# A change to a kernel

A Trainium2 kernel in raw Bass. Each change is traced through the code before it is run; then its result is given, and at the end why.

## The inputs

From the reference program:

~~~python
kernel_name = 'mk_adj_preln_d1_adj_r2_568cc6'
_drawn_inputs = setup_inputs
def setup_inputs(seed: int=0):
    np.random.seed(seed)
    _w = jnp.asarray
    def _rec_inputs():
        import jax
        import jax.numpy as jnp
        _gk = jax.random.key(seed)
        x = 7.22e-05 + 1 * jax.random.normal(jax.random.fold_in(_gk, 1), (4096, 256), jnp.float32)
        _a = jax.random.bernoulli(jax.random.fold_in(_gk, 2), 0.000488281, (4096, 4096))
        _a = jnp.logical_or(_a, jnp.eye(4096, dtype=bool))
        _af = _a.astype(jnp.float32)
        _af = _af * jax.random.uniform(jax.random.fold_in(_gk, 3), (4096, 4096), jnp.float32, 0.05, 1)
        adj = _af
        return (x, adj)
    x, adj = _rec_inputs()
    def _L0_gnn_setup():
        import jax, jax.numpy as jnp
        import numpy as np
        N = 8192
        F_IN = 256
        F_OUT = 256
        key = jax.random.key(seed)
        k = jax.random.split(key, 6)
        h = jax.random.normal(k[0], (N, F_IN), dtype=jnp.float32)
        adj = jax.random.uniform(k[1], (N, N), dtype=jnp.float32)
        W_neigh = jax.random.normal(k[2], (F_OUT, F_IN), dtype=jnp.float32) * (1.0 / np.sqrt(F_IN))
        b_neigh = jax.random.normal(k[3], (F_OUT,), dtype=jnp.float32) * 0.01
        W_self = jax.random.normal(k[4], (F_OUT, F_IN), dtype=jnp.float32) * (1.0 / np.sqrt(F_IN))
        b_self = jax.random.normal(k[5], (F_OUT,), dtype=jnp.float32) * 0.01
        return {'h': h, 'adj': adj, 'W_neigh': W_neigh, 'b_neigh': b_neigh, 'W_self': W_self, 'b_self': b_self}
    _L0_gnn_all = _L0_gnn_setup()
    _L0_gnn_in = {k: v for k, v in _L0_gnn_all.items() if k in ('W_neigh', 'b_neigh', 'W_self', 'b_self')}
    del _L0_gnn_all
    return {'x': x, 'adj': adj, 'L0_gnn_W_neigh': _L0_gnn_in['W_neigh'], 'L0_gnn_b_neigh': _L0_gnn_in['b_neigh'], 'L0_gnn_W_self': _L0_gnn_in['W_self'], 'L0_gnn_b_self': _L0_gnn_in['b_self']}
def setup_inputs(seed=0):
    import zlib
    import numpy as np
    out = dict(_drawn_inputs(seed))
    spreads = {}
    factors = {'L0_gnn_b_neigh': 8.0, 'L0_gnn_b_self': 8.0}
    for name, (base, spread) in spreads.items():
        noise = np.random.default_rng([zlib.crc32(name.encode()), seed]).standard_normal(out[name].shape)
        drawn = base * np.exp(spread * noise) if base else spread * noise
        out[name] = jnp.asarray(drawn.astype(out[name].dtype))
    for name, factor in factors.items():
        out[name] = (out[name] * factor).astype(out[name].dtype)
    return out
~~~

## The kernel

This version passes the check below. Parts that the changes do not touch are left out, as marked.

~~~python
from contextlib import ExitStack
import concourse.bass as bass
from concourse import mybir
P = 128
ALU = mybir.AluOpType
ACT = mybir.ActivationFunctionType
AX = mybir.AxisListType
F32 = mybir.dt.float32
# ... lines 9 to 18 stand in the diff
    KC = F // P
    R = UI * P
    S = Q * U
    assert U * UJ == T and Q * UI == T and F == 2 * P and Q % 2 == 0 and Q == 8 and U == 16
    order = [(s % 2, s // 2) for s in range(2 * U - 4)] + [(q, u) for q in range(2) for u in range(U - 2, U)]
# ... lines 24 to 42 stand in the diff
        def sem(name):
            return ctx.enter_context(nc.semaphore(name))
# ... lines 45 to 55 stand in the diff
        p_lo = sb("p_lo", [P, KC, R], F32R)
# ... lines 57 to 71 stand in the diff
        rstd = sb("rstd", [P, T])
# ... lines 73 to 86 stand in the diff
        s_hi0 = sem("first_half_unit_hi")
        s_lo0 = sem("first_half_unit_lo")
        s_zero = sem("ident_zeroed")
        s_ident = sem("ident_ready")
        s_fold = sem("fold_step_done")
        s_quarter = sem("in_quarter_ready")
        s_flipped = sem("sums_flipped")
        s_part = sem("part_sums_ready")
# ... lines 95 to 97 left out
        s_bsum = sem("b_sum_ready")
        s_stats = sem("stats_done")
        s_mv = sem("mv_done")
        s_rstd = sem("rstd_step_done")
        s_minus = sem("minus_means_ready")
        s_norm = sem("norm_ready")
        s_h = sem("h_pair_ready")
        s_hhi = sem("h_hi_ready")
        s_hlo = sem("h_lo_ready")
        s_hi = sem("adj_hi_ready")
        s_lo = sem("adj_lo_ready")
        s_add = sem("unit_added")
        s_dadd = [sem(f"unit_added_by_dma{q}") for q in range(2)]
        s_used = sem("adj_unit_used")
        s_half = sem("first_feature_half_complete")
        s_phi = sem("p_hi_ready")
        s_plo = sem("p_lo_ready")
        s_again = sem("h_again_ready")
        s_turned = sem("h_turned")
        s_hthi = sem("ht_hi_ready")
        s_htlo = sem("ht_lo_ready")
# ... lines 119 to 125 stand in the diff
        s_rdeg = sem("rdeg_ready")
        s_weighed = sem("weighed")
        s_joined = sem("rows_joined")
        s_relu = sem("relu_ready")
        s_final = sem("rows_final")
        s_last = sem("last_rows_joined")
        s_tail = [sem(f"last_rows_final{b}") for b in range(UI)]
        s_out = sem("out_stored")
        MAIN = [[0, 1], [2, 3]]
        SMALL = [4, 5]
        TURNED = [6, 7]
        SUMMED = 7
        TAIL = [4, 5, 0, 1]
        block = ctx.enter_context(nc.Block())
        @block.sync
        def _(sp):
            def load_x(p):
# ... lines 143 to 176 stand in the diff
                    sp.dma_start(w_raw[:, :, 1, :], ws).then_inc(s_w, 16)
                if s == 13:
                    sp.dma_start(b_raw[:, 0, :], bn.broadcast_to([P, F])).then_inc(s_b, 16)
                    sp.dma_start(b_raw[:, 1, :], bs.broadcast_to([P, F])).then_inc(s_b, 16)
# ... lines 181 to 215 stand in the diff
            def make_fold():
                nc.gpsimd.memset(fold[:, :], 0.0).then_inc(s_fold, 1)
                for n, d in enumerate(range(-96, 128, 32)):
                    pool.wait_ge(s_fold, n + 1)
                    nc.gpsimd.affine_select(out=fold[:, :], in_=fold[:, :], compare_op=ALU.not_equal, fill=1.0,
                                            base=d, pattern=[[-1, P]], channel_multiplier=1).then_inc(s_fold, 1)
            def add_bias(q):
                pool.wait_ge(s_owned, q + 1)
                if q == 0:
                    pool.wait_ge(s_bsum, 1)
                nc.gpsimd.tensor_tensor(own[:, :, :], own[:, :, :], b_sum[:, :, :].broadcast_to([P, UI, F]), ALU.add) \
                  .then_inc(s_ownb, 1)
            def add_x(q):
                rows = slice(q * UI, (q + 1) * UI)
                pool.wait_ge(s_relu, q + 1)
                nc.gpsimd.tensor_tensor(x_sb[:, rows, :], x_sb[:, rows, :], own[:, :, :], ALU.add).then_inc(s_final, 1)
            nc.gpsimd.memset(ident[:, :], 0.0).then_inc(s_zero, 1)
# ... lines 233 to 253 stand in the diff
                        add_bias(q)
# ... lines 255 to 296 stand in the diff
                for k in range(KC):
                    act.wait_ge(s_turned, 2 * q + k + 1)
                    nc.scalar.activation(ht_hi[:, k, :], banks[:, TURNED[k], :], ACT.Copy).then_inc(s_hthi, 1)
            def take_own(q):
# ... lines 301 to 303 left out
                nc.scalar.activation(own[:, 0:2, :], banks[:, SMALL[0], :].rearrange("p (t f) -> p t f", t=2), ACT.Copy)
                nc.scalar.activation(own[:, 2:4, :], banks[:, SMALL[1], :].rearrange("p (t f) -> p t f", t=2), ACT.Copy) \
                  .then_inc(s_owned, 1)
            def product_high(q):
                if q >= 1:
                    act.wait_ge(s_weighed, 2 * q)
                for k in range(KC):
                    if k == 0:
                        act.wait_ge(s_half, q + 1)
                    else:
                        act.wait_ge(s_used, last_unit[q] + 1)
                    nc.scalar.activation(p_hi[:, k, :], banks[:, MAIN[q % 2][k], :], ACT.Copy).then_inc(s_phi, 1)
# ... lines 316 to 323 stand in the diff
                split_unit(s)
                for p in range(1, PAIRS):
                    if s == make_at[p]:
# ... lines 327 to 338 stand in the diff
                        take_own(q)
                    if s == product_at[q]:
                        product_high(q)
# ... lines 342 to 353 stand in the diff
                for t in tiles:
                    last = nc.vector.bn_stats(stats[:, t, :], x_sb[:, t, :])
                last.then_inc(s_stats, 1)
                dve.wait_ge(s_stats, need)
                for t in tiles:
                    last = nc.vector.bn_aggr(mv[:, t, :], stats[:, t, :])
                last.then_inc(s_mv, 1)
# ... lines 361 to 372 stand in the diff
            def first_half_unit(a):
                dve.wait_ge(*((s_hi0, 1) if a == 0 else (s_hi, 1)))
                nc.vector.tensor_tensor(adj_lo[:, 0, a, :], adj_raw[:, 0, a, :], adj_hi[:, 0, a, :].bitcast(F32),
                                        ALU.subtract).then_inc(s_lo0 if a == 0 else s_lo, 1)
            def split_h(p):
                dve.wait_ge(s_hhi, p)
                nc.vector.tensor_tensor(h_lo[:, 2 * p:2 * p + 2, :], h_row[:, p % 2, :, :],
                                        h_hi[:, 2 * p:2 * p + 2, :].bitcast(F32), ALU.subtract).then_inc(s_hlo, 1)
            def split_unit(s):
                r = s % RING
# ... lines 383 to 414 stand in the diff
                    dve.wait_ge(s_hthi, 2 * q + k + 1)
                    nc.vector.tensor_tensor(ht_lo[:, k, :], banks[:, TURNED[k], :], ht_hi[:, k, :].bitcast(F32),
                                            ALU.subtract).then_inc(s_htlo, 1)
            def product_low(q):
                for k in range(KC):
                    dve.wait_ge(s_phi, 2 * q + k + 1)
                    nc.vector.tensor_tensor(p_lo[:, k, :], banks[:, MAIN[q % 2][k], :], p_hi[:, k, :].bitcast(F32),
                                            ALU.subtract).then_inc(s_plo, 1)
            def degrees(q):
                dve.wait_ge(s_summed, q + 1)
                if q == 0:
                    dve.wait_ge(s_quarter, 5)
                nc.vector.tensor_tensor(picked[:, :, :], banks[:, SUMMED, 0:R // 32].rearrange("p (t n) -> p t n", n=4),
                                        in_quarter[:, :, :], ALU.mult).then_inc(s_deg, 1)
                dve.wait_ge(s_deg, 3 * q + 1)
                nc.vector.tensor_reduce(deg[:, 2, :], picked[:, :, :], AX.X, ALU.add).then_inc(s_deg, 1)
                dve.wait_ge(s_deg, 3 * q + 2)
                nc.vector.tensor_scalar(deg[:, 0, :], deg[:, 2, :], DEG_EPS, None, ALU.add).then_inc(s_deg, 1)
                dve.wait_ge(s_deg, 3 * q + 3)
                nc.vector.reciprocal(deg[:, 1, :], deg[:, 0, :]).then_inc(s_rdeg, 1)
            def join_rows(q):
                dve.wait_ge(s_weighed, 2 * q + 2)
                dve.wait_ge(s_ownb, q + 1)
                dve.wait_ge(s_rdeg, q + 1)
                for t in range(UI):
                    last = nc.vector.scalar_tensor_tensor(
# ... lines 441 to 466 stand in the diff
                    split_h(order[s][1])
                split_unit(s)
                for p in range(4, PAIRS):
                    if s == norm_at[p]:
# ... lines 471 to 477 stand in the diff
                    dve.wait_ge(s_b, 32)
                    nc.vector.tensor_tensor(b_sum[:, 0, :], b_raw[:, 0, :], b_raw[:, 1, :], ALU.add).then_inc(s_bsum, 1)
                for q in range(Q):
                    if s == turn_at[q] + 4:
# ... lines 482 to 493 stand in the diff
            dve.wait_ge(s_rdeg, Q)
            for t in range(UI):
# ... lines 496 to 502 stand in the diff
                                               op0=ALU.max, op1=ALU.add).then_inc(s_tail[t], 1)
        @block.tensor
# ... lines 505 to 518 stand in the diff
                done.then_inc(s_used, 1)
# ... lines 520 to 544 stand in the diff
                    pe.wait_ge(s_htlo, 2 * q)
                if q >= 1:
                    pe.wait_ge(s_deg, 3 * q)
                for k in range(KC):
                    for t in range(UI):
                        last = nc.tensor.transpose(banks[:, TURNED[k], t * P:(t + 1) * P],
                                                   h_row[:, t // 2, t % 2, k * P:(k + 1) * P], ident[:, :])
                    last.then_inc(s_turned, 1)
            def small_product(bank, high, low, which, t):
                cols = slice(t * P, (t + 1) * P)
                terms = [(m, w, k) for k in range(KC) for m, w in ((high, w_hi), (high, w_lo), (low, w_hi))]
                for n, (m, w, k) in enumerate(terms):
                    last = nc.tensor.matmul(bank, m[:, k, cols], w[:, k, which, :], start=(n == 0),
                                            stop=(n == len(terms) - 1))
                return last
            def own_product(q):
# ... lines 561 to 565 left out
                for t in range(UI):
                    last = small_product(banks[:, SMALL[t // 2], (t % 2) * F:(t % 2 + 1) * F], ht_hi, ht_lo, 1, t)
                    if t % 2 == 1:
                        last.then_inc(s_own, 1)
            def sum_degrees(q):
                pe.wait_ge(s_part, q + 1)
                pe.wait_ge(s_htlo, 2 * q + 2)
                if q == 0:
                    pe.wait_ge(s_fold, 8)
                else:
                    pe.wait_ge(s_deg, 3 * q)
                nc.tensor.matmul(banks[:, SUMMED, 0:R // 32], fold[:, :], part[:, :], start=True, stop=True) \
                  .then_inc(s_summed, 1)
            def weigh(q):
                pe.wait_ge(s_plo, 2 * q + 2)
                pe.wait_ge(s_owned, q + 1)
                for t in range(UI):
                    last = small_product(banks[:, SMALL[t // 2], (t % 2) * F:(t % 2 + 1) * F], p_hi, p_lo, 0, t)
                    if t % 2 == 1:
                        last.then_inc(s_weighed, 1)
            def weigh_last():
                pe.wait_ge(s_owned, Q)
                for k in range(KC):
                    pe.wait_ge(s_plo, 2 * (Q - 1) + k + 1)
                    for t in range(UI):
                        cols = slice(t * P, (t + 1) * P)
                        for n, (m, w) in enumerate(((p_hi, w_hi), (p_hi, w_lo), (p_lo, w_hi))):
                            last = nc.tensor.matmul(banks[:, TAIL[t], 0:F], m[:, k, cols], w[:, k, 0, :],
                                                    start=(k == 0 and n == 0), stop=(k == KC - 1 and n == 2))
                        if k == KC - 1:
# ... lines 596 to 607 stand in the diff
                    if s == own_at[q]:
                        own_product(q)
                    if s == weigh_at[q]:
# ... lines 611 to 616 stand in the diff
    import concourse.bacc as bacc
    from concourse.bass_utils import run_bass_kernel_spmd
    x, adj, wn, bn, ws, bs = (np.asarray(a) for a in (
        x, adj, L0_gnn_W_neigh, L0_gnn_b_neigh, L0_gnn_W_self, L0_gnn_b_self))
    N, F = x.shape
    T, Q, U = N // P, N // (UI * P), N // (UJ * P)
    def turned_weights(w):
        return w.T.reshape(F // P, P, F).transpose(1, 0, 2)
    arrays = {
        "x_in": x.reshape(T, P, F).transpose(1, 0, 2),
        "adj_in": adj.reshape(Q, UI * P, U, UJ, P).transpose(0, 2, 4, 3, 1),
        "w_neigh": turned_weights(wn),
        "w_self": turned_weights(ws),
        "b_neigh": bn.reshape(1, F),
        "b_self": bs.reshape(1, F),
# ... lines 632 to 636 left out
    args.append(nc.dram_tensor("rows_out", (P, T, F), F32, kind="ExternalOutput").ap())
    gnn_layer(nc, *args)
    result = run_bass_kernel_spmd(nc, [arrays], core_ids=[0])
    rows = result.results[0]["rows_out"]
    return np.ascontiguousarray(rows.transpose(1, 0, 2)).reshape(N, F)
~~~

## The check

Each version is built for the chip and then run in the instruction-level simulator with its race detector on. The run must end, and the outputs must be finite and agree with the reference within bounds. A version can fail by a data race, a semaphore race, a deadlock, NaN or inf, wrong values, a read of memory that it has not written, or a refusal by the build. The simulator fills memory that was never written with NaN and refuses most reads of bytes that still belong to an earlier tile.

## Change 1, to the kernel above

~~~diff
--- before.py
+++ after.py
@@ -9,10 +9,11 @@
 F32R = mybir.dt.float32r
 LN_EPS = 1e-5
 DEG_EPS = 1e-5
+RAW = 6
 RING = 4
 UJ = 2
 UI = 4
-WARM = 9
+WARM = 34
 def gnn_layer(nc, x, adj, wn, ws, bn, bs, out):
     _, T, F = x.shape
     Q, U, _, _, _ = adj.shape
@@ -24,19 +25,23 @@
     order += [(s // U, s % U) for s in range(2 * U, S)]
     last_unit = [max(s for s in range(S) if order[s][0] == q) for q in range(Q)]
     PAIRS = T // 2
-    by_dma = [(0, 0), (1, 0)] + [(1 - u % 2, u) for u in range(1, U - 3)]
+    by_dma = [(0, u) for u in (0, 1, 3, 5, 7, 9, 11)] + [(1, u) for u in (0, 1, 2, 4, 6, 8, 10)]
+    dma_from = [5, 8, 11, 15, 18, 22, 25, 28, 30, 33, 35, 38, 40, 43]
     by_vector = [order[s] not in by_dma for s in range(S)]
     vector_added = [sum(by_vector[:s + 1]) for s in range(S)]
     first_added = [min(s for s in range(S) if order[s][0] == q and by_vector[s]) for q in range(Q)]
-    turn_at = [32, 43, 53, 62] + [16 * q + 8 for q in range(4, Q)]
-    own_at = [36, 47, 57, 66] + [16 * q + 11 for q in range(4, Q)]
-    weigh_at = [38, 49, 59, 68] + [16 * (q + 1) + 2 for q in range(4, Q)]
+    turn_at = [32, 44, 58, 68, 78] + [16 * q + 8 for q in range(5, Q)]
+    own_at = [36, 48, 61, 71, 81] + [16 * q + 11 for q in range(5, Q)]
+    weigh_at = [38, 53, 63, 73, 83] + [16 * (q + 1) + 2 for q in range(5, Q)]
     degrees_at = [w + 1 for w in weigh_at[:-1]]
-    product_at = [31, 42, 52] + [last_unit[q] + 3 for q in range(3, Q)]
+    product_at = [31, 42, 57] + [last_unit[q] + 3 for q in range(3, Q)]
+    fold_at = [30, 33] + [last_unit[q] + 1 for q in range(2, Q - 1)]
+    halves_at = [(32, 35), (50, 51)]
+    flip_at = [37, 52, 55] + [last_unit[q] + 2 for q in range(3, Q - 1)]
+    runs_at = [38, 53, 56] + [last_unit[q] + 3 for q in range(3, Q - 1)]
     norm_at = [0, 0, 1, 2] + [2 * p - 5 for p in range(4, PAIRS)]
     make_at = [0, 2, 3] + [2 * p - 2 for p in range(3, PAIRS - 1)] + [2 * PAIRS - 5]
     split_at = [0, 2, 3] + [2 * p - 1 for p in range(3, PAIRS - 1)] + [2 * PAIRS - 4]
-    sums_at = [38, 45, 54, 64] + last_unit[4:]
     with ExitStack() as ctx:
         def sb(name, shape, dt=F32):
             return ctx.enter_context(nc.sbuf_tensor(name, shape, dt))
@@ -45,11 +50,10 @@
         x_sb = sb("x_sb", [P, T, F])
         h_hi = sb("h_hi", [P, T, F], F32R)
         h_lo = sb("h_lo", [P, T, F], F32R)
-        adj_raw = sb("adj_raw", [P, RING, UJ, R])
+        adj_raw = sb("adj_raw", [P, RAW, UJ, R])
         adj_hi = sb("adj_hi", [P, RING, UJ, R], F32R)
         adj_lo = sb("adj_lo", [P, RING, UJ, R], F32R)
         h_row = sb("h_row", [P, 2, 2, F])
-        w_raw = sb("w_raw", [P, KC, 2, F])
         w_hi = sb("w_hi", [P, KC, 2, F], F32R)
         w_lo = sb("w_lo", [P, KC, 2, F], F32R)
         p_hi = sb("p_hi", [P, KC, R], F32R)
@@ -57,15 +61,14 @@
         ht_hi = sb("ht_hi", [P, KC, R], F32R)
         ht_lo = sb("ht_lo", [P, KC, R], F32R)
         own = sb("own", [P, UI, F])
-        total = sb("total", [P, 3, UJ, R])
+        total = sb("total", [P, 2, UJ, R])
         total_dma = sb("total_dma", [P, 2, UJ, R])
-        sums = sb("sums", [P, R])
+        sums = sb("sums", [P, 2, R])
         fold = sb("fold", [P, P])
         in_quarter = sb("in_quarter", [P, UI, 4])
         part = sb("part", [P, R // 32])
         picked = sb("picked", [P, UI, 4])
         ident = sb("ident", [P, P])
-        b_raw = sb("b_raw", [P, 2, F])
         b_sum = sb("b_sum", [P, 1, F])
         stats = sb("stats", [P, T, 6])
         mv = sb("mv", [P, T, 2])
@@ -73,14 +76,17 @@
         shift = sb("shift", [P, T])
         consts = sb("consts", [P, 3, 2])
         deg = sb("deg", [P, 3, UI])
+        w_raw = own[:, :, :].rearrange("p (k w) f -> p k w f", w=2)
+        b_raw = sums[:, 0, :].rearrange("p (b f) -> p b f", b=2)
         banks = ctx.enter_context(nc.psum_tensor("banks", [P, 8, 512], F32))
         s_x = [sem(f"x_pair_loaded{n}") for n in range(PAIRS)]
         s_x1 = sem("x_second_tile_loaded")
         s_w = sem("w_loaded")
         s_b = sem("b_loaded")
-        s_raw = [sem(f"adj_raw_loaded{r}") for r in range(RING)]
-        s_raw0 = sem("first_half_unit_loaded")
+        s_raw = [sem(f"adj_raw_loaded{r}") for r in range(RAW)]
         s_warm = sem("warm_zeroed")
+        s_var = sem("first_tiles_variances")
+        s_first = sem("first_tiles_offsets")
         s_y = sem("first_tiles_scaled")
         s_hhi0 = sem("first_tiles_h_hi")
         s_hlo0 = sem("first_tile_h_lo")
@@ -119,7 +125,8 @@
         s_own = sem("own_product_done")
         s_owned = sem("own_product_taken")
         s_ownb = sem("own_with_bias")
-        s_both = sem("both_totals_joined")
+        s_folded = sem("total_folded")
+        s_both = sem("dma_half_joined")
         s_sums = sem("degree_sums_joined")
         s_summed = sem("degrees_summed")
         s_deg = sem("degree_step_done")
@@ -143,34 +150,24 @@
                 sp.dma_start(x_sb[:, 2 * p:2 * p + 2, :], x[:, 2 * p:2 * p + 2, :]).then_inc(s_x[p], 16)
             def load_unit(s):
                 q, u = order[s]
-                if s >= RING:
-                    old = s - RING
+                if s >= RAW:
+                    old = s - RAW
                     sp.wait_ge(s_hi, old + 1)
                     sp.wait_ge(s_lo, old + 1)
                     if by_vector[old]:
                         sp.wait_ge(s_add, vector_added[old])
-                sp.dma_start(adj_raw[:, s % RING, :, :], adj[q, u, :, :, :]).then_inc(s_raw[s % RING], 16)
+                sp.dma_start(adj_raw[:, s % RAW, :, :], adj[q, u, :, :, :]).then_inc(s_raw[s % RAW], 16)
             def store_rows(q):
                 rows = slice(q * UI, (q + 1) * UI)
                 sp.wait_ge(s_final, q + 1)
                 sp.dma_start(out[:, rows, :], x_sb[:, rows, :]).then_inc(s_out, 16)
             sp.dma_start(x_sb[:, 0, :], x[:, 0, :]).then_inc(s_x[0], 16)
-            sp.dma_start(adj_raw[:, 0, 0, :], adj[0, 0, :, 0, :]).then_inc(s_raw0, 16)
-            sp.dma_start(x_sb[:, 1, :], x[:, 1, :]).then_inc(s_x1, 16)
-            load_x(1)
-            sp.dma_start(adj_raw[:, 0, 1, :], adj[0, 0, :, 1, :]).then_inc(s_raw[0], 16)
-            load_unit(1)
-            load_unit(2)
-            load_x(2)
-            load_unit(3)
-            load_x(3)
-            for s in range(RING, S):
+            for s in range(S):
                 load_unit(s)
-                if s == RING:
-                    load_x(4)
-                    load_x(5)
-                if s > RING and s % 2 == 0 and s // 2 + 3 < PAIRS:
-                    load_x(s // 2 + 3)
+                if s in (2, 3, 4):
+                    load_x(s)
+                if s >= 7 and s % 2 == 1 and (s + 3) // 2 < PAIRS:
+                    load_x((s + 3) // 2)
                 if s == 9:
                     sp.dma_start(w_raw[:, :, 0, :], wn).then_inc(s_w, 16)
                 if s == 11:
@@ -181,35 +178,29 @@
                 for q in range(Q - 1):
                     if s == weigh_at[q] + 12:
                         store_rows(q)
-            for b in range(2):
+            for b in (3, 0, 1):
                 row = slice((Q - 1) * UI + b, (Q - 1) * UI + b + 1)
                 sp.wait_ge(s_tail[b], 1)
                 sp.dma_start(out[:, row, :], x_sb[:, row, :]).then_inc(s_out, 16)
             sp.wait_ge(s_out, 16 * (Q - 1 + UI))
         @block.gpsimd
         def _(pool):
-            def scale_of(cols, need):
-                pool.wait_ge(s_mv, need)
-                n = cols.stop - cols.start
-                nc.gpsimd.tensor_tensor(rstd[:, cols], mv[:, cols, 1], consts[:, 0, 0:n], ALU.add).then_inc(s_rstd, 1)
-                pool.wait_ge(s_rstd, 2 * need - 1)
-                nc.gpsimd.tensor_tensor(rstd[:, cols], rstd[:, cols], consts[:, 1, 0:n], ALU.pow).then_inc(s_rstd, 1)
-            def shift_of(cols, need, g):
-                pool.wait_ge(s_rstd, 2 * need)
-                pool.wait_ge(s_minus, g + 1)
-                nc.gpsimd.tensor_tensor(shift[:, cols], shift[:, cols], rstd[:, cols], ALU.mult).then_inc(s_norm, 1)
-            def minus_means(cols):
-                nc.gpsimd.tensor_tensor(shift[:, cols], mv[:, cols, 0], consts[:, 2, :], ALU.mult).then_inc(s_minus, 1)
             def norm(p):
                 cols = slice(2 * p, 2 * p + 2)
-                scale_of(cols, p + 2)
-                minus_means(cols)
-                shift_of(cols, p + 2, p)
+                pool.wait_ge(s_mv, p + 2)
+                nc.gpsimd.tensor_tensor(rstd[:, cols], mv[:, cols, 1], consts[:, 0, :], ALU.add).then_inc(s_rstd, 1)
+                pool.wait_ge(s_rstd, 2 * p)
+                nc.gpsimd.tensor_tensor(rstd[:, cols], rstd[:, cols], consts[:, 1, :], ALU.pow).then_inc(s_rstd, 1)
+                nc.gpsimd.tensor_tensor(shift[:, cols], mv[:, cols, 0], consts[:, 2, :], ALU.mult).then_inc(s_minus, 1)
+                pool.wait_ge(s_rstd, 2 * p + 1)
+                pool.wait_ge(s_minus, p - 1)
+                nc.gpsimd.tensor_tensor(shift[:, cols], shift[:, cols], rstd[:, cols], ALU.mult).then_inc(s_norm, 1)
             def add_unit(n):
                 q, u = by_dma[n]
-                pool.wait_ge(s_used, 5 * n // 2 + 2)
-                if n >= 2:
-                    pool.wait_ge(s_dadd[q], 16 * (n // 2))
+                prior = sum(by_dma[m][0] == q for m in range(n))
+                pool.wait_ge(s_used, dma_from[n])
+                if prior >= 1:
+                    pool.wait_ge(s_dadd[q], 16 * prior)
                     pool.dma_start(total_dma[:, q, :, :], adj[q, u, :, :, :], accum_op=ALU.add).then_inc(s_dadd[q], 16)
                 else:
                     pool.dma_start(total_dma[:, q, :, :], adj[q, u, :, :, :]).then_inc(s_dadd[q], 16)
@@ -233,21 +224,21 @@
             for n, value in enumerate((LN_EPS, -0.5, -1.0)):
                 nc.gpsimd.memset(consts[:, n, :], value).then_inc(s_consts, 1)
             pool.wait_ge(s_consts, 3)
-            scale_of(slice(0, 1), 1)
-            scale_of(slice(1, 2), 2)
-            minus_means(slice(0, 2))
-            shift_of(slice(0, 2), 2, 0)
+            for n, cols in enumerate((slice(0, 1), slice(1, 2), slice(2, 4))):
+                pool.wait_ge(s_var, n + 1)
+                nc.gpsimd.tensor_tensor(rstd[:, cols], rstd[:, cols], consts[:, 1, 0:cols.stop - cols.start], ALU.pow) \
+                  .then_inc(s_rstd, 1)
             pool.wait_ge(s_zero, 1)
             nc.gpsimd.affine_select(out=ident[:, :], in_=ident[:, :], compare_op=ALU.not_equal, fill=1.0,
                                     base=0, pattern=[[-1, P]], channel_multiplier=1).then_inc(s_ident, 1)
             for s in range(S):
-                for p in range(1, PAIRS):
+                for p in range(2, PAIRS):
                     if s == norm_at[p]:
                         norm(p)
                 if s == 30:
                     make_fold()
                 for n in range(len(by_dma)):
-                    if s == 5 * n // 2 + 5:
+                    if s == dma_from[n] + 3:
                         add_unit(n)
                 for q in range(Q):
                     if s == own_at[q] + 5 and q < Q - 1:
@@ -255,42 +246,43 @@
                     if s == weigh_at[q] + 7 and q < Q - 1:
                         add_x(q)
             add_bias(Q - 1)
-            row = (Q - 1) * UI
-            pool.wait_ge(s_relu, Q)
-            nc.gpsimd.tensor_tensor(x_sb[:, row, :], x_sb[:, row, :], own[:, 0, :], ALU.add).then_inc(s_tail[0], 1)
+            for t in range(2):
+                row = (Q - 1) * UI + t
+                pool.wait_ge(s_relu, Q + t)
+                nc.gpsimd.tensor_tensor(x_sb[:, row, :], x_sb[:, row, :], own[:, t, :], ALU.add).then_inc(s_tail[t], 1)
         @block.scalar
         def _(act):
             def split_unit(s):
-                r = s % RING
-                act.wait_ge(s_raw[r], 16 * (s // RING + 1))
+                act.wait_ge(s_raw[s % RAW], 16 * (s // RAW + 1))
                 if s >= RING:
                     act.wait_ge(s_used, s - RING + 1)
-                nc.scalar.activation(adj_hi[:, r, :, :], adj_raw[:, r, :, :], ACT.Copy).then_inc(s_hi, 1)
+                nc.scalar.activation(adj_hi[:, s % RING, :, :], adj_raw[:, s % RAW, :, :], ACT.Copy).then_inc(s_hi, 1)
             def normalise(t, slot):
                 return nc.scalar.activation(slot, x_sb[:, t, :], ACT.Relu, bias=shift[:, t:t + 1], scale=rstd[:, t:t + 1])
             def make_h(p):
-                act.wait_ge(s_norm, p + 1)
-                if p >= 2:
+                if p == 1:
+                    act.wait_ge(s_first, 3)
+                else:
+                    act.wait_ge(s_norm, p - 1)
                     act.wait_ge(s_hlo, p - 1)
                 normalise(2 * p, h_row[:, p % 2, 0, :])
                 normalise(2 * p + 1, h_row[:, p % 2, 1, :]).then_inc(s_h, 1)
             def first_split(a):
-                act.wait_ge(s_y, a + 1)
-                nc.scalar.activation(h_hi[:, a, :], h_row[:, 0, a, :], ACT.Relu).then_inc(s_hhi0, 1)
+                act.wait_ge(s_first, a + 1)
+                normalise(a, h_hi[:, a, :]).then_inc(s_hhi0, 1)
             def first_half_unit(a):
-                act.wait_ge(*((s_raw0, 16) if a == 0 else (s_raw[0], 16)))
+                act.wait_ge(s_raw[0], 16)
                 nc.scalar.activation(adj_hi[:, 0, a, :], adj_raw[:, 0, a, :], ACT.Copy).then_inc(s_hi0 if a == 0 else s_hi, 1)
             def split_h(p):
                 act.wait_ge(s_h, p)
                 nc.scalar.activation(h_hi[:, 2 * p:2 * p + 2, :], h_row[:, p % 2, :, :], ACT.Copy).then_inc(s_hhi, 1)
-            def make_h_again(q):
+            def make_h_again(q, t):
                 if q == 0:
                     act.wait_ge(s_hlo, T // 2)
                 else:
                     act.wait_ge(s_turned, 2 * q)
-                for t in range(UI):
-                    last = normalise(q * UI + t, h_row[:, t // 2, t % 2, :])
-                last.then_inc(s_again, 1)
+                normalise(q * UI + t, h_row[:, t // 2, 0, :])
+                normalise(q * UI + t + 1, h_row[:, t // 2, 1, :]).then_inc(s_again, 1)
             def turned_high(q):
                 if q >= 1:
                     act.wait_ge(s_own, 2 * q)
@@ -316,8 +308,11 @@
             def relu(q):
                 act.wait_ge(s_joined, q + 1)
                 nc.scalar.activation(own[:, :, :], own[:, :, :], ACT.Relu).then_inc(s_relu, 1)
+            act.wait_ge(s_warm, 1)
+            nc.scalar.dma_start(x_sb[:, 1, :], x[:, 1, :]).then_inc(s_x1, 16)
+            nc.scalar.dma_start(x_sb[:, 2:4, :], x[:, 2:4, :]).then_inc(s_x[1], 16)
+            first_split(0)
             first_half_unit(0)
-            first_split(0)
             first_half_unit(1)
             first_split(1)
             for s in range(1, S):
@@ -327,12 +322,12 @@
                         make_h(p)
                     if s == split_at[p]:
                         split_h(p)
-                if s == 29:
+                if s == 28:
                     act.wait_ge(s_w, 32)
                     nc.scalar.activation(w_hi[:, :, :, :], w_raw[:, :, :, :], ACT.Copy).then_inc(s_whi, 1)
                 for q in range(Q):
-                    if s == turn_at[q] + 1:
-                        make_h_again(q)
+                    if s in (turn_at[q], turn_at[q] + 1):
+                        make_h_again(q, 2 * (s - turn_at[q]))
                     if s == turn_at[q] + 4:
                         turned_high(q)
                     if s == own_at[q] + 4:
@@ -342,12 +337,12 @@
                     if s == weigh_at[q] + 6:
                         relu(q)
             product_high(Q - 1)
-            act.wait_ge(s_last, 1)
-            nc.scalar.activation(own[:, 0, :], own[:, 0, :], ACT.Relu).then_inc(s_relu, 1)
-            for b in range(2, UI):
-                row = slice((Q - 1) * UI + b, (Q - 1) * UI + b + 1)
-                act.wait_ge(s_tail[b], 1)
-                nc.scalar.dma_start(out[:, row, :], x_sb[:, row, :]).then_inc(s_out, 16)
+            for t in range(2):
+                act.wait_ge(s_last, t + 1)
+                nc.scalar.activation(own[:, t, :], own[:, t, :], ACT.Relu).then_inc(s_relu, 1)
+            act.wait_ge(s_tail[2], 1)
+            row = slice((Q - 1) * UI + 2, (Q - 1) * UI + 3)
+            nc.scalar.dma_start(out[:, row, :], x_sb[:, row, :]).then_inc(s_out, 16)
         @block.vector
         def _(dve):
             def statistics(tiles, need):
@@ -361,12 +356,20 @@
             def pair_statistics(p):
                 dve.wait_ge(s_x[p], 16)
                 statistics((2 * p, 2 * p + 1), p + 2)
+            def first_variances(cols, n):
+                dve.wait_ge(s_mv, n)
+                nc.vector.tensor_scalar(rstd[:, cols], mv[:, cols, 1], LN_EPS, None, ALU.add).then_inc(s_var, 1)
+            def first_offsets(cols, n):
+                dve.wait_ge(s_rstd, n)
+                nc.vector.scalar_tensor_tensor(out=shift[:, cols], in0=mv[:, cols, 0], scalar=-1.0, in1=rstd[:, cols],
+                                               op0=ALU.mult, op1=ALU.mult).then_inc(s_first, 1)
             def first_scaled(t):
-                dve.wait_ge(s_rstd, 2 * t + 2)
+                dve.wait_ge(s_rstd, t + 1)
                 nc.vector.tensor_scalar(h_row[:, 0, t, :], x_sb[:, t, :], mv[:, t, 0:1], rstd[:, t:t + 1],
                                         ALU.subtract, ALU.mult).then_inc(s_y, 1)
             def first_low(t):
                 dve.wait_ge(s_hhi0, t + 1)
+                dve.wait_ge(s_y, t + 1)
                 nc.vector.scalar_tensor_tensor(out=h_lo[:, t, :], in0=h_row[:, 0, t, :], scalar=0.0,
                                                in1=h_hi[:, t, :].bitcast(F32), op0=ALU.max, op1=ALU.subtract) \
                   .then_inc(s_hlo0 if t == 0 else s_hlo, 1)
@@ -383,32 +386,47 @@
                 dve.wait_ge(s_hi, s + 1)
                 if s >= RING:
                     dve.wait_ge(s_used, s - RING + 1)
-                nc.vector.tensor_tensor(adj_lo[:, r, :, :], adj_raw[:, r, :, :], adj_hi[:, r, :, :].bitcast(F32),
+                nc.vector.tensor_tensor(adj_lo[:, r, :, :], adj_raw[:, s % RAW, :, :], adj_hi[:, r, :, :].bitcast(F32),
                                         ALU.subtract).then_inc(s_lo, 1)
             def add_unit(s):
                 q, u = order[s]
                 if s == first_added[q]:
-                    if q >= 3:
-                        dve.wait_ge(s_sums, q - 2)
-                    nc.vector.tensor_copy(total[:, q % 3, :, :], adj_raw[:, s % RING, :, :]).then_inc(s_add, 1)
+                    if q >= 2:
+                        dve.wait_ge(s_folded, q - 1)
+                    nc.vector.tensor_copy(total[:, q % 2, :, :], adj_raw[:, s % RAW, :, :]).then_inc(s_add, 1)
                 else:
                     dve.wait_ge(s_add, vector_added[s] - 1)
-                    nc.vector.tensor_tensor(total[:, q % 3, :, :], total[:, q % 3, :, :], adj_raw[:, s % RING, :, :],
+                    nc.vector.tensor_tensor(total[:, q % 2, :, :], total[:, q % 2, :, :], adj_raw[:, s % RAW, :, :],
                                             ALU.add).then_inc(s_add, 1)
-            def join_sums(q):
+            def fold_sums(q):
                 dve.wait_ge(s_add, vector_added[last_unit[q]])
+                if q == 0:
+                    dve.wait_ge(s_bsum, 1)
+                if q >= 2:
+                    dve.wait_ge(s_flipped, q - 1)
+                nc.vector.tensor_tensor(sums[:, q % 2, :], total[:, q % 2, 0, :], total[:, q % 2, 1, :], ALU.add) \
+                  .then_inc(s_folded, 1)
+            def join_half(q, a):
+                dve.wait_ge(s_dadd[q], 16 * sum(b == q for b, _ in by_dma))
+                if a == 0:
+                    dve.wait_ge(s_folded, q + 1)
+                else:
+                    dve.wait_ge(s_both, 2 * q + 1)
+                nc.vector.tensor_tensor(sums[:, q % 2, :], sums[:, q % 2, :], total_dma[:, q, a, :], ALU.add) \
+                  .then_inc(s_both, 1)
+            def flip_sums(q):
                 if q < 2:
-                    dve.wait_ge(s_dadd[q], 16 * (len(by_dma) // 2))
-                    nc.vector.tensor_tensor(total[:, q % 3, :, :], total[:, q % 3, :, :], total_dma[:, q, :, :], ALU.add) \
-                      .then_inc(s_both, 1)
-                    dve.wait_ge(s_both, q + 1)
-                nc.vector.tensor_tensor(sums[:, :], total[:, q % 3, 0, :], total[:, q % 3, 1, :], ALU.add).then_inc(s_sums, 1)
-                dve.wait_ge(s_sums, q + 1)
-                nc.vector.transpose(total[:, q % 3, 0, :], sums[:, :]).then_inc(s_flipped, 1)
+                    dve.wait_ge(s_both, 2 * q + 2)
+                else:
+                    dve.wait_ge(s_folded, q + 1)
+                if q >= 1:
+                    dve.wait_ge(s_part, q)
+                nc.vector.transpose(total_dma[:, 0, 0, :], sums[:, q % 2, :]).then_inc(s_flipped, 1)
+            def sum_runs(q):
                 dve.wait_ge(s_flipped, q + 1)
                 if q >= 1:
                     dve.wait_ge(s_summed, q)
-                nc.vector.tensor_reduce(part[:, :], total[:, q % 3, 0, :].rearrange("p (c s) -> p c s", s=32), AX.X, ALU.add) \
+                nc.vector.tensor_reduce(part[:, :], total_dma[:, 0, 0, :].rearrange("p (c s) -> p c s", s=32), AX.X, ALU.add) \
                   .then_inc(s_part, 1)
             def turned_low(q):
                 for k in range(KC):
@@ -441,26 +459,32 @@
                         out=own[:, t, :], in0=banks[:, SMALL[t // 2], (t % 2) * F:(t % 2 + 1) * F],
                         scalar=deg[:, 1, t:t + 1], in1=own[:, t, :], op0=ALU.mult, op1=ALU.add)
                 last.then_inc(s_joined, 1)
-            nc.vector.memset(p_hi[:, 0, :].bitcast(F32), 0.0).then_inc(s_warm, 1)
+            nc.vector.memset(p_hi[:, 0, 0:P].bitcast(F32), 0.0).then_inc(s_warm, 1)
             nc.vector.memset(in_quarter[:, :, :], 0.0).then_inc(s_quarter, 1)
             dve.wait_ge(s_quarter, 1)
             for n in range(4):
                 nc.vector.memset(in_quarter[32 * n:32 * n + 32, :, n], 1.0).then_inc(s_quarter, 1)
             dve.wait_ge(s_x[0], 16)
             statistics((0,), 1)
+            first_variances(slice(0, 1), 1)
+            first_offsets(slice(0, 1), 1)
             first_scaled(0)
             dve.wait_ge(s_x1, 16)
             statistics((1,), 2)
+            first_variances(slice(1, 2), 2)
+            first_low(0)
             first_half_unit(0)
-            first_low(0)
+            first_offsets(slice(1, 2), 2)
+            first_scaled(1)
+            first_low(1)
+            first_half_unit(1)
             pair_statistics(1)
-            first_scaled(1)
-            first_half_unit(1)
-            first_low(1)
+            first_variances(slice(2, 4), 3)
             split_unit(1)
+            first_offsets(slice(2, 4), 3)
             pair_statistics(2)
+            split_h(1)
             split_unit(2)
-            split_h(1)
             pair_statistics(3)
             for s in range(3, S):
                 if s < T and (s % 2 == 0 and s < T - 2 or s == T - 3):
@@ -471,7 +495,7 @@
                         pair_statistics(p)
                 if by_vector[s]:
                     add_unit(s)
-                if s == 30:
+                if s == 29:
                     dve.wait_ge(s_whi, 1)
                     nc.vector.tensor_tensor(w_lo[:, :, :, :], w_raw[:, :, :, :], w_hi[:, :, :, :].bitcast(F32),
                                             ALU.subtract).then_inc(s_wlo, 1)
@@ -482,12 +506,24 @@
                         turned_low(q)
                     if s == product_at[q]:
                         product_low(q)
-                    if s == sums_at[q]:
-                        join_sums(q)
+                for q in range(Q - 1):
+                    if s == fold_at[q]:
+                        fold_sums(q)
+                    for a in range(2):
+                        if q < 2 and s == halves_at[q][a]:
+                            join_half(q, a)
+                    if s == flip_at[q]:
+                        flip_sums(q)
+                    if s == runs_at[q]:
+                        sum_runs(q)
+                for q in range(Q):
                     if s == weigh_at[q] + 4:
                         degrees(q)
                     if s == weigh_at[q] + 5:
                         join_rows(q)
+            fold_sums(Q - 1)
+            flip_sums(Q - 1)
+            sum_runs(Q - 1)
             degrees(Q - 1)
             product_low(Q - 1)
             dve.wait_ge(s_ownb, Q)
@@ -496,7 +532,7 @@
                 dve.wait_ge(s_weighed, 2 * (Q - 1) + t + 1)
                 nc.vector.scalar_tensor_tensor(out=own[:, t, :], in0=banks[:, TAIL[t], 0:F], scalar=deg[:, 1, t:t + 1],
                                                in1=own[:, t, :], op0=ALU.mult, op1=ALU.add).then_inc(s_last, 1)
-            for t in range(1, UI):
+            for t in range(2, UI):
                 row = (Q - 1) * UI + t
                 dve.wait_ge(s_last, t + 1)
                 nc.vector.scalar_tensor_tensor(out=x_sb[:, row, :], in0=own[:, t, :], scalar=0.0, in1=x_sb[:, row, :],
@@ -505,14 +541,14 @@
         def _(pe):
             def first_unit():
                 for a in range(UJ):
-                    for stage, (m, part) in enumerate(((h_hi, adj_hi), (h_hi, adj_lo), (h_lo, adj_hi))):
+                    for stage, (m, part) in enumerate(((h_hi, adj_hi), (h_lo, adj_hi), (h_hi, adj_lo))):
                         if stage == 0:
                             pe.wait_ge(*((s_hi0, 1) if a == 0 else (s_hi, 1)))
                             pe.wait_ge(s_hhi0, a + 1)
                         elif stage == 1:
+                            pe.wait_ge(*((s_hlo0, 1) if a == 0 else (s_hlo, 1)))
+                        else:
                             pe.wait_ge(*((s_lo0, 1) if a == 0 else (s_lo, 1)))
-                        else:
-                            pe.wait_ge(*((s_hlo0, 1) if a == 0 else (s_hlo, 1)))
                         for k in range(KC):
                             done = nc.tensor.matmul(banks[:, MAIN[0][k], :], m[:, a, k * P:(k + 1) * P], part[:, 0, a, :],
                                                     start=(a == 0 and stage == 0), stop=False)
@@ -520,25 +556,58 @@
             def add_unit(s):
                 q, u = order[s]
                 r = s % RING
+                if u == 0 and q >= 2:
+                    pe.wait_ge(s_plo, 2 * (q - 1))
+                for stage, (m, part) in enumerate(((h_hi, adj_hi), (h_lo, adj_hi), (h_hi, adj_lo))):
+                    if stage == 0:
+                        pe.wait_ge(s_hi, s + 1)
+                        if 2 <= s < T:
+                            pe.wait_ge(s_hhi, u)
+                    elif stage == 1:
+                        if 2 <= s < T:
+                            pe.wait_ge(s_hlo, u + 1)
+                    else:
+                        pe.wait_ge(s_lo, s + 1)
+                    for k in range(KC):
+                        for a in range(UJ):
+                            j = UJ * u + a
+                            done = nc.tensor.matmul(banks[:, MAIN[q % 2][k], :], m[:, j, k * P:(k + 1) * P], part[:, r, a, :],
+                                                    start=(j == 0 and stage == 0), stop=False)
+                done.then_inc(s_used, 1)
+            def close_block(s):
+                q, u = order[s]
+                r = s % RING
                 if s < T:
                     pe.wait_ge(s_hlo, u + 1)
-                if u == 0 and q >= 2:
-                    pe.wait_ge(s_plo, 2 * (q - 1))
                 pe.wait_ge(s_lo, s + 1)
                 for k in range(KC):
                     bank = banks[:, MAIN[q % 2][k], :]
                     feats = slice(k * P, (k + 1) * P)
                     for a in range(UJ):
                         j = UJ * u + a
-                        first, last = j == 0, j == T - 1
-                        nc.tensor.matmul(bank, h_hi[:, j, feats], adj_hi[:, r, a, :], start=first, stop=False)
+                        nc.tensor.matmul(bank, h_hi[:, j, feats], adj_hi[:, r, a, :], start=False, stop=False)
                         nc.tensor.matmul(bank, h_lo[:, j, feats], adj_hi[:, r, a, :], start=False, stop=False)
-                        done = nc.tensor.matmul(bank, h_hi[:, j, feats], adj_lo[:, r, a, :], start=False, stop=last)
-                    if k == 0 and u == U - 1:
+                        done = nc.tensor.matmul(bank, h_hi[:, j, feats], adj_lo[:, r, a, :], start=False, stop=(a == UJ - 1))
+                    if k == 0:
                         done.then_inc(s_half, 1)
                 done.then_inc(s_used, 1)
+            def close_last(k):
+                bank = banks[:, MAIN[(Q - 1) % 2][k], :]
+                feats = slice(k * P, (k + 1) * P)
+                for s in (S - 2, S - 1):
+                    pe.wait_ge(s_lo, s + 1)
+                    for a in range(UJ):
+                        j = UJ * order[s][1] + a
+                        last = s == S - 1 and a == UJ - 1
+                        nc.tensor.matmul(bank, h_hi[:, j, feats], adj_hi[:, s % RING, a, :], start=False, stop=False)
+                        nc.tensor.matmul(bank, h_lo[:, j, feats], adj_hi[:, s % RING, a, :], start=False, stop=False)
+                        done = nc.tensor.matmul(bank, h_hi[:, j, feats], adj_lo[:, s % RING, a, :], start=False, stop=last)
+                if k == 0:
+                    done.then_inc(s_half, 1)
+                else:
+                    done.then_inc(s_used, 2)
             def turn(q):
-                pe.wait_ge(s_again, q + 1)
+                pe.wait_ge(s_again, 2 * q + 2)
                 if q == 0:
                     pe.wait_ge(s_ident, 1)
                 else:
@@ -596,12 +665,13 @@
                             last.then_inc(s_weighed, 1)
             pe.wait_ge(s_warm, 1)
             for _ in range(WARM):
-                nc.tensor.matmul(banks[:, SMALL[0], :], p_hi[:, 0, 0:P], p_hi[:, 0, :], start=True, stop=True)
+                nc.tensor.matmul(banks[:, SMALL[0], 0:P], p_hi[:, 0, 0:P], p_hi[:, 0, 0:P], start=True, stop=True)
             first_unit()
-            for s in range(1, S):
-                if s == S - 1:
-                    sum_degrees(Q - 1)
-                add_unit(s)
+            for s in range(1, S - 2):
+                if s in last_unit:
+                    close_block(s)
+                else:
+                    add_unit(s)
                 for q in range(Q):
                     if s == turn_at[q]:
                         turn(q)
@@ -611,6 +681,9 @@
                         weigh(q)
                     if q < Q - 1 and s == degrees_at[q]:
                         sum_degrees(q)
+            close_last(0)
+            sum_degrees(Q - 1)
+            close_last(1)
             weigh_last()
 def kernel(x, adj, L0_gnn_W_neigh, L0_gnn_b_neigh, L0_gnn_W_self, L0_gnn_b_self):
     import numpy as np
~~~

### Trace

1. Hunks in diff order.
- `RAW = 6`, `WARM = 34`; new `by_dma`, `dma_from` and step tables.
- `adj_raw` has 6 slots, `total` 2, `sums` is `[P, 2, R]`. `w_raw` is a view of `own`, `b_raw` of `sums[:, 0]`.
- New semaphores `s_var`, `s_first`, `s_folded`.
- SP: loads index by `RAW`; x schedule moved; tail stores b = 3, 0, 1.
- Pool: `norm` from p = 2, three first pows, `prior`, two tail adds.
- ACT: `first_split` normalises; `make_h_again` is split; two x DMAs; `w_hi` at s = 28.
- DVE: first tiles; `join_sums` cut into `fold_sums`, `join_half`, `flip_sums`, `sum_runs`; `w_lo` at 29.
- PE: staged `add_unit`, `close_block`, `close_last`; narrower warm-up on bank 4.

2. Numbers. T = 32, U = 16, S = 128, R = 512. Steps 0..27 alternate q = 0, 1; s = 28, 29 are (0,14), (0,15); s = 30, 31 are (1,14), (1,15). `last_unit` = 29, 31, 47, 63, ..., 127.

3. Space, KiB per partition: x_sb, h_hi, h_lo 96; adj_raw 24; adj_hi, adj_lo 32; h_row 4; w_hi, w_lo 8; p 8; ht 8; own 4; total 8; total_dma 8; sums 4; sum 204 = 208896 B. Small tensors: fold 512, ident 512, b_sum 1024, stats 768, mv 256, rstd 128, shift 128, in_quarter 64, part 64, picked 64, consts 24, deg 48 = 3592 B. Total 212488 B. The Trainium skill, "SBUF — State Buffer", gives about 208 KiB usable: about 300 B spare. The change itself is +8 −4 −4 +2 −2 = 0 KiB, so it fits as before.

4. Raw ring. Does load s overwrite a slot still read? `load_unit(6)` waits `s_hi`, `s_lo` ≥ 1, which unit 0's second halves give after the first halves on the same engines. For vector units it waits `vector_added[old]`. ACT waits `16*(s//6+1)`: s = 127 is slot 1, 352. DVE `add_unit(s)` follows its `split_unit(s)`, which waited `s_hi` ≥ s+1, so the data has landed.

5. x loads. Tile 0 by SP, tile 1 and pair 1 by ACT, pairs 2..4 at s = 2..4, pairs 5..15 at s = 7..27. Pair p loads at 2p−3, which needs ACT unit 2p−9 only; DVE needs it at 2p−5. No cycle.

6. First tiles. `s_rstd` is 1, 2, 3 after the pows, each behind `s_var`. `norm(2)`: add gives 4, wait 4, pow gives 5, wait 5; `s_minus` 1 = p−1; `s_norm` reaches p−1, which `make_h(p)` waits. `s_mv` ≥ p+2 matches. `first_low` now waits `s_y`. Does `make_h(1)` need `s_hlo`? It writes `h_row` slot 1, untouched earlier. `make_h(2)` waits `s_hlo` ≥ 1, from `first_low(1)`, the last reader of slot 0. ACT's fused `x*rstd+shift` and DVE's `(x−m)*rstd` differ by rounding, which `h_lo` absorbs.

7. Start-up cycle? ACT s = 2 `make_h(1)` needs `first_offsets(2:4)`, after DVE `split_unit(1)`, needing ACT unit 1: earlier. DVE `split_h(1)` needs only that ACT step. PE s = 2 waits `s_hhi` ≥ 1, `s_hlo` ≥ 2; PE s = 1 uses tiles 0, 1, already waited in `first_unit`. Pair 15: ACT s = 28, DVE `split_h(15)` at s = 29 (left-out operator assumed away: the line itself is cut, but `s == T - 3` selects u = 15), and `close_block(29)` waits `s_hlo` ≥ 16.

8. `w_raw` in `own`. Readers: ACT at 28, DVE at 29. First overwrite is `take_own(0)` at ACT s = 40. Its waits are left out. ACT `split_unit(40)` waits `s_used` ≥ 37, PE unit 36 waited `s_lo` ≥ 37, and that DVE instruction follows the `w_lo` read. Ordered, on the same footing as other in-order engine chains. The DMA writes at s = 9, 11 have no earlier access.

9. `b_raw` in `sums[:, 0]`. The `b_sum` add sits near s = 29 by the printed context; `fold_sums(0)` at 30 waits `s_bsum` ≥ 1 before writing.

10. DMA sums. The step list of n is nondecreasing. n = 0..6 are q = 0 with `prior` 0..6; n = 7 is a plain copy into slot 1. Both end at 112 = 16·7, which `join_half` waits. One DMA per semaphore is in flight. Cycle? q = 0's last DMA needs `s_used` ≥ 25 at pool step 28; DVE joins at 32. q = 1's last is at pool step 46 with `s_used` ≥ 43; before it stand `add_bias(0)` at 41 and `add_x(0)` at 45, which needs `relu(0)` (ACT 44), `join_rows(0)` (DVE 43), all before DVE 50.

11. Sum chain. `total` slot 0 is reused at s = 32 behind `s_folded` ≥ 1 (DVE 30); slot 1 at s = 48 behind 2 (DVE 33). `fold_sums(2)` at 48 waits `s_flipped` ≥ 1 (37); `fold_sums(3)` at 64 waits 2 (52). `s_both` runs 1, 2 (32, 35), 3, 4 (50, 51). `flip_sums(0)` overwrites `total_dma[:,0,0]` after `s_both` ≥ 2; later flips wait `s_part` ≥ q. Flip and run order: 37/38, 52/53, 55/56, 65/66, ..., in q order. `fold_sums(7)` waits 6, given at 113.

12. Degrees. `sum_degrees(q)` at PE 39, 54, 64, 74, 84, 99, 115 against `sum_runs` at DVE 38, 53, 56, 66, 82, 98, 114: each earlier. `sum_runs(2)` at DVE 56 waits `s_summed` ≥ 2 (PE 54). Bank 7: `turn(2)` at PE 58 waits `s_deg` ≥ 6, DVE 57. `sum_degrees(1)` waits `s_htlo` ≥ 4 (DVE 48) and `s_deg` ≥ 3 (DVE 42).

13. Products. `product_high(1)` at ACT 42 waits `s_weighed` ≥ 2 (PE 38); PE 48 waits `s_plo` ≥ 4 (DVE 42). `product_high(2)` at 57 waits PE 53; PE 64 needs `s_plo` ≥ 6 (DVE 57). PE 32 waits `s_plo` ≥ 2 from DVE 31, before `make_h_again(0)` at ACT 32, 33; of PE's counts, ACT `split_unit(33)` needs only `s_used` ≥ 30. `turn` runs after unit s on PE; ACT step s+1 needs `s_used` ≥ s−2. `s_again` counts two per q, matching `2q+2`. `take_own(1)` at ACT 52 follows `add_x(0)`; `weigh(1)` at PE 53 follows it.

14. Accumulation. In `add_unit`, `start` fires at j = 0, stage 0 once per k, the first write of each bank. Stage 2 waits `s_lo`. All six products per bank are present.

15. Tail. PE loop ends at 125, `s_used` = 126; ACT units 126, 127 wait 123, 124. `close_last(0)` makes `s_half` 8; `close_last(1)` adds 2, giving 128 = `last_unit[7]+1`. ACT then reads bank 2 while PE writes banks 3 and 7. `s_lo` ≥ 128 implies `s_hi`. `sum_degrees(7)` needs DVE's closing chain, which needs no PE work beyond `s_summed` ≥ 7. `s_relu` 8, 9 gate pool rows 0, 1; DVE does rows 2, 3. `s_out`: 7 + 3 + 1 = 11 stores = 176.

16. Warm-up reads only `p_hi[:, 0, 0:P]`, the zeroed columns. An increment of 2 from a matmul is new; every wait on `s_used` is a `wait_ge`, so none is skipped.

17. No fault follows from the printed lines. The riskiest new accesses are the aliases: `own` over `w_raw`, closed through `pe.wait_ge(s_lo, s + 1)` and ACT's `s_used` wait, and the transpose into `total_dma`, closed by `s_both` and `s_part`. Residual risk lies in the left-out waits. The version is forecast to pass.

Verdict before the run: it passes the check (chance of passing: 80 in 100).

### Result

The version passed the check. It also gave the right result on a Trainium2 chip.

## Why change 1 passed

A near version failed with a data race:

~~~text
PsumBankConflict: PSUM bank conflict (core 0): Activation READ(banks) and the earlier PE WRITE(banks) both use PSUM bank 2, partitions 0-31, and nothing orders them: the earlier instruction is PE instruction #2003 and engine Activation is only synchronized with PE instructions through #2001.
Prior Instruction I-4914 :  PE Matmult wait:S[adj_lo_ready]>=127 out=[dt.float32@banks_set+1280:[[4096, 128], [1, 256]]] in=[dt.float32r@adj_hi_set+2304:[[4096, 128], [1, 256]], dt.float32r@h_hi_set+7168:[[8192, 128], [1, 128]]] start_tensor_calc=False stop_tensor_calc=False tile_size=(128, 128) tile_position=(0, 0) 
[cut]
~~~

From that version to this one (the hunks that bear on the fault; 4 others are left out):

~~~diff
--- before.py
+++ after.py
@@ -117,5 +117,4 @@
         s_used = sem("adj_unit_used")
         s_half = sem("first_feature_half_complete")
-        s_upper = sem("last_block_upper_rows_complete")
         s_phi = sem("p_hi_ready")
         s_plo = sem("p_lo_ready")
@@ -306,14 +309,4 @@
                 act.wait_ge(s_joined, q + 1)
                 nc.scalar.activation(own[:, :, :], own[:, :, :], ACT.Relu).then_inc(s_relu, 1)
-            def last_product(half):
-                rows = slice(half * R // 2, (half + 1) * R // 2)
-                for k in range(KC):
-                    if half == 0:
-                        act.wait_ge(s_upper, 1)
-                    elif k == 0:
-                        act.wait_ge(s_half, Q)
-                    else:
-                        act.wait_ge(s_used, S)
-                    nc.scalar.activation(p_hi[:, k, rows], banks[:, MAIN[(Q - 1) % 2][k], rows], ACT.Copy).then_inc(s_phi, 1)
             act.wait_ge(s_warm, 1)
             nc.scalar.dma_start(x_sb[:, 1, :], x[:, 1, :]).then_inc(s_x1, 16)
@@ -344,7 +337,8 @@
                     if s == weigh_at[q] + 6:
                         relu(q)
-            act.wait_ge(s_weighed, 2 * (Q - 1))
-            last_product(0)
-            last_product(1)
+            product_high(Q - 1)
+            for t in range(2):
+                act.wait_ge(s_last, t + 1)
+                nc.scalar.activation(own[:, t, :], own[:, t, :], ACT.Relu).then_inc(s_relu, 1)
             act.wait_ge(s_tail[2], 1)
             row = slice((Q - 1) * UI + 2, (Q - 1) * UI + 3)
@@ -445,10 +439,4 @@
                     nc.vector.tensor_tensor(p_lo[:, k, :], banks[:, MAIN[q % 2][k], :], p_hi[:, k, :].bitcast(F32),
                                             ALU.subtract).then_inc(s_plo, 1)
-            def last_product_low(half):
-                rows = slice(half * R // 2, (half + 1) * R // 2)
-                for k in range(KC):
-                    dve.wait_ge(s_phi, 2 * (Q - 1) + 2 * half + k + 1)
-                    nc.vector.tensor_tensor(p_lo[:, k, rows], banks[:, MAIN[(Q - 1) % 2][k], rows],
-                                            p_hi[:, k, rows].bitcast(F32), ALU.subtract).then_inc(s_plo, 1)
             def degrees(q):
                 dve.wait_ge(s_summed, q + 1)
@@ -537,7 +525,6 @@
             flip_sums(Q - 1)
             sum_runs(Q - 1)
-            last_product_low(0)
             degrees(Q - 1)
-            last_product_low(1)
+            product_low(Q - 1)
             dve.wait_ge(s_ownb, Q)
             dve.wait_ge(s_rdeg, Q)
@@ -604,21 +592,17 @@
                         done.then_inc(s_half, 1)
                 done.then_inc(s_used, 1)
-            def close_half(half):
-                rows = slice(half * R // 2, (half + 1) * R // 2)
-                for k in range(KC):
-                    bank = banks[:, MAIN[(Q - 1) % 2][k], rows]
-                    feats = slice(k * P, (k + 1) * P)
-                    for s in (S - 2, S - 1):
-                        pe.wait_ge(s_lo, s + 1)
-                        for a in range(UJ):
-                            j = UJ * order[s][1] + a
-                            last = half == 1 and s == S - 1 and a == UJ - 1
-                            nc.tensor.matmul(bank, h_hi[:, j, feats], adj_hi[:, s % RING, a, rows], start=False, stop=False)
-                            nc.tensor.matmul(bank, h_lo[:, j, feats], adj_hi[:, s % RING, a, rows], start=False, stop=False)
-                            done = nc.tensor.matmul(bank, h_hi[:, j, feats], adj_lo[:, s % RING, a, rows], start=False, stop=last)
-                    if half == 1 and k == 0:
-                        done.then_inc(s_half, 1)
-                if half == 0:
-                    done.then_inc(s_upper, 1)
+            def close_last(k):
+                bank = banks[:, MAIN[(Q - 1) % 2][k], :]
+                feats = slice(k * P, (k + 1) * P)
+                for s in (S - 2, S - 1):
+                    pe.wait_ge(s_lo, s + 1)
+                    for a in range(UJ):
+                        j = UJ * order[s][1] + a
+                        last = s == S - 1 and a == UJ - 1
+                        nc.tensor.matmul(bank, h_hi[:, j, feats], adj_hi[:, s % RING, a, :], start=False, stop=False)
+                        nc.tensor.matmul(bank, h_lo[:, j, feats], adj_hi[:, s % RING, a, :], start=False, stop=False)
+                        done = nc.tensor.matmul(bank, h_hi[:, j, feats], adj_lo[:, s % RING, a, :], start=False, stop=last)
+                if k == 0:
+                    done.then_inc(s_half, 1)
                 else:
                     done.then_inc(s_used, 2)
@@ -692,7 +682,7 @@
                     if q < Q - 1 and s == degrees_at[q]:
                         sum_degrees(q)
-            close_half(0)
+            close_last(0)
             sum_degrees(Q - 1)
-            close_half(1)
+            close_last(1)
             weigh_last()
 def kernel(x, adj, L0_gnn_W_neigh, L0_gnn_b_neigh, L0_gnn_W_self, L0_gnn_b_self):
~~~

The most exposed place was the new tail, where the last block (q = 7) accumulates in banks 2 and 3 (`MAIN[1]`). `close_last(k)` finishes one whole bank: k = 0 ends with `done.then_inc(s_half, 1)`, making 8, and k = 1 with `done.then_inc(s_used, 2)`, making 128. `product_high(Q - 1)` reads bank 2 after `act.wait_ge(s_half, q + 1)`, while PE writes only banks 7 and 3, and reads bank 3 after `act.wait_ge(s_used, last_unit[q] + 1)`.

The near version cut the tail by columns. `close_half(0)` wrote columns 0..255 of both banks and raised `s_upper`. `last_product(0)` then read those columns while `close_half(1)` wrote columns 256..511 of bank 2. The message names that pair: an Activation read and I-4914, whose output `banks_set+1280` is 2·512 + 256, waiting on `adj_lo_ready>=127`, the s = 126 wait. ACT was ordered only through PE #2001, likely the `s_upper` increment; the write was #2003.

The rule is in the Trainium skill, "PSUM — Partial Sum Buffer": two engines on one bank and quadrant collide even at disjoint columns, raising an error and mostly giving readers wrong data, so the guard goes by bank. The message agrees. The near version on a chip: not run. This version was right on the chip.

The trace in hindsight. Step 15 decided it: ACT reads bank 2 behind `s_half` = 8 while PE writes banks 3 and 7, and `s_used` goes from 126 to 128. Four steps hold a false detail, none of which changes the verdict. Step 11 says that the `s_flipped` count of 6 for `fold_sums(7)` is given at 113; `flip_sums(5)` gives it at 97, and 113 gives 7. Step 5 says that the load of pair p needs only ACT unit 2p−9; `load_unit` also waits for DVE's `s_lo` of that unit, and for `s_add` on a vector unit, which still come before DVE step 2p−5. Step 7 calls the line that selects `split_h(15)` cut, but it is printed. Step 15 says that DVE's closing chain needs no PE work beyond `s_summed` ≥ 7; the chain also stands behind DVE's `split_unit(127)`, which waits `s_used` ≥ 124, a count that PE passes before `close_last(0)`.

Steps 7 and 9 rest on printed lines: the condition with `s == T - 3` stands directly above `split_h(order[s][1])`, and the `b_sum` add follows the `w_lo` subtract inside `if s == 29:`. Step 8 closed without the left-out waits of `take_own`, step 13 partly on them. Step 3 summed only printed tensors, 212488 B. The pass settles the space margin, the matmul increment of 2, and that the race detector accepts the `w_raw` and `b_raw` aliases as ordered.

To carry over. When a change lets ScalarE or VectorE start draining a PSUM accumulation early, check that the wait covers the last matmul into that whole bank and quadrant, not only into the columns being read. Splitting the tail by bank allows the overlap; splitting one bank by columns does not.
